# Shared mask buffer across the two phases, a re-banked attention-input tail split between the Scalar and Vector engines, and a shorter softmax-bias chain

A Trainium2 kernel in raw Bass, reviewed for correctness before it was run.

## The reference

~~~python
import numpy as np
import jax
import jax.numpy as jnp
def _softmax(x, axis=-1):
    return jax.nn.softmax(x, axis=axis)
def _gelu(x):
    return jax.nn.gelu(x, approximate=True)
def _silu(x):
    return jax.nn.silu(x)
def _sigmoid(x):
    return jax.nn.sigmoid(x)
def _layernorm(x, axis=-1, eps=1e-5):
    m = jnp.mean(x, axis=axis, keepdims=True)
    v = jnp.var(x, axis=axis, keepdims=True)
    return (x - m) / jnp.sqrt(v + eps)
def _scatter_add(tgt, idx, src, axis=0):
    return tgt.at[idx].add(src)
def _segment_sum(src, seg, n):
    return jax.ops.segment_sum(src, seg, n)
kernel_name = 'mk_adj_preln_d2_adj_128_79e8d4'
def setup_inputs(seed: int = 0):
    np.random.seed(seed)
    _w = jnp.asarray
    def _rec_inputs():
        import jax
        import jax.numpy as jnp
        _gk = jax.random.key(seed)
        x = -0.0005207 + 1.001 * jax.random.normal(jax.random.fold_in(_gk, 1), (8192, 128), jnp.float32)
        _w = (1.0 + jnp.arange(8192, dtype=jnp.float32)) ** -0.5
        _w = _w / _w.mean()
        _pij = jnp.clip(0.00390625 * _w[:, None] * _w[None, :], 0.0, 1.0)
        _a = jax.random.uniform(jax.random.fold_in(_gk, 2), (8192, 8192)) < _pij
        _a = jnp.logical_or(_a, jnp.eye(8192, dtype=bool))
        _af = _a.astype(jnp.float32)
        _af = _af * jax.random.uniform(jax.random.fold_in(_gk, 3), (8192, 8192), jnp.float32, 0.05, 1)
        adj = _af
        return x, adj
    x, adj = _rec_inputs()
    def _L0_gnn_setup():
        import jax, jax.numpy as jnp
        import numpy as np
        N = 16384
        IN_DIM = 128
        OUT_DIM = 128
        def _message(X, A, W):
            deg = jnp.sum(A, axis=1, keepdims=True)
            A_norm = A / jnp.where(deg > 0, deg, 1.0)
            return A_norm @ X @ W
        key = jax.random.key(seed)
        k1, k2, k3, k4 = jax.random.split(key, 4)
        X = jax.random.normal(k1, (N, IN_DIM), dtype=jnp.float32)
        A = jax.random.uniform(k2, (N, N), dtype=jnp.float32)
        W_in = jax.random.normal(k3, (IN_DIM, OUT_DIM), dtype=jnp.float32) / np.sqrt(IN_DIM)
        W_out = jax.random.normal(k4, (IN_DIM, OUT_DIM), dtype=jnp.float32) / np.sqrt(IN_DIM)
        return {'X': X, 'A': A, 'W_in': W_in, 'W_out': W_out}
    _L0_gnn_all = _L0_gnn_setup()
    _L0_gnn_in = {k: v for k, v in _L0_gnn_all.items() if k in ('W_in', 'W_out', )}
    del _L0_gnn_all
    def _L1_gnn_setup():
        import jax, jax.numpy as jnp
        import numpy as np
        NEG = -9000000000000000.0
        ALPHA = 0.2
        key = jax.random.key(seed)
        k1, k2, k3, k4, k5 = jax.random.split(key, 5)
        N, F_in, F_out = (8192, 128, 128)
        x = jax.random.normal(k1, (N, F_in), dtype=jnp.float32)
        adj = jax.random.randint(k2, (N, N), 0, 2).astype(jnp.float32)
        W = jax.random.normal(k3, (F_in, F_out), dtype=jnp.float32) * (1.0 / np.sqrt(F_in))
        a1 = jax.random.normal(k4, (F_out,), dtype=jnp.float32) * (1.0 / np.sqrt(2 * F_out))
        a2 = jax.random.normal(k5, (F_out,), dtype=jnp.float32) * (1.0 / np.sqrt(2 * F_out))
        a_bias = jnp.zeros((1,), dtype=jnp.float32)
        return {'x': x, 'adj': adj, 'W': W, 'a1': a1, 'a2': a2, 'a_bias': a_bias}
    _L1_gnn_all = _L1_gnn_setup()
    _L1_gnn_in = {k: v for k, v in _L1_gnn_all.items() if k in ('W', 'a1', 'a2', 'a_bias', )}
    del _L1_gnn_all
    return {
        "x": x,
        "adj": adj,
        "L0_gnn_W_in": _L0_gnn_in["W_in"],
        "L0_gnn_W_out": _L0_gnn_in["W_out"],
        "L1_gnn_W": _L1_gnn_in["W"],
        "L1_gnn_a1": _L1_gnn_in["a1"],
        "L1_gnn_a2": _L1_gnn_in["a2"],
        "L1_gnn_a_bias": _L1_gnn_in["a_bias"],
    }
def reference(x, adj, L0_gnn_W_in, L0_gnn_W_out, L1_gnn_W, L1_gnn_a1, L1_gnn_a2, L1_gnn_a_bias):
    import jax
    import jax.numpy as jnp
    def _L0_gnn_ref(X, A, W_in, W_out):
        import jax, jax.numpy as jnp
        import numpy as np
        N = 16384
        IN_DIM = 128
        OUT_DIM = 128
        def _message(X, A, W):
            deg = jnp.sum(A, axis=1, keepdims=True)
            A_norm = A / jnp.where(deg > 0, deg, 1.0)
            return A_norm @ X @ W
        X_in = _message(X, A, W_in)
        X_out = _message(X, A.T, W_out)
        return X_in + X_out
    def _L1_gnn_ref(x, adj, W, a1, a2, a_bias):
        import jax, jax.numpy as jnp
        import numpy as np
        NEG = -9000000000000000.0
        ALPHA = 0.2
        h = x @ W
        s1 = h @ a1
        s2 = h @ a2
        e = jax.nn.leaky_relu(s1[:, None] + s2[None, :] + a_bias[0], negative_slope=ALPHA)
        e = jnp.where(adj > 0, e, NEG)
        attention = jax.nn.softmax(e, axis=1)
        return attention @ h
    h = jnp.maximum(_layernorm(x, axis=-1), 0.0)
    x = x + _L0_gnn_ref(h, adj, L0_gnn_W_in, L0_gnn_W_out)
    h = jnp.maximum(_layernorm(x, axis=-1), 0.0)
    x = x + _L1_gnn_ref(h, adj, L1_gnn_W, L1_gnn_a1, L1_gnn_a2, L1_gnn_a_bias)
    return x
_drawn_inputs = setup_inputs
def setup_inputs(seed=0):
    import zlib
    import numpy as np
    out = dict(_drawn_inputs(seed))
    spreads = {}
    factors = {}
    for name, (base, spread) in spreads.items():
        noise = np.random.default_rng([zlib.crc32(name.encode()), seed]).standard_normal(out[name].shape)
        drawn = base * np.exp(spread * noise) if base else spread * noise
        out[name] = jnp.asarray(drawn.astype(out[name].dtype))
    for name, factor in factors.items():
        out[name] = (out[name] * factor).astype(out[name].dtype)
    return out
~~~

## The kernel before

This version passed the check below.

Parts that the change does not touch are left out, as marked.

~~~python
from contextlib import ExitStack
import concourse.bass as bass
from concourse import mybir
F32 = mybir.dt.float32
F32R = mybir.dt.float32r
U8 = mybir.dt.uint8
ALU = mybir.AluOpType
ACT = mybir.ActivationFunctionType
AX_X = mybir.AxisListType.X
P = 128
EPS = 1e-5
SLOPE = 0.2
CAP = float(2.0 ** 90)
def graph_layers(nc, x, adj, w_in, w_out, w_att, a1, a2, a_bias, out):
    N, D = x.shape
    assert D == P
    NT = N // P
    IT = 4
    ROWS = IT * P
    IB = N // ROWS
    JT = 8
    COLS = JT * P
    CB = N // COLS
    STEPS = CB * IB
    SUB = JT // 2
    LNT = 8
    assert SUB == IT and CB * LNT == NT and IB == 2 * CB
    x_rows = x.rearrange("(c t p) d -> c p t d", p=P, t=LNT)
    adj_v = adj.rearrange("(b t p) (c w) -> b c p t w", t=IT, p=P, w=COLS)
    mask_dram = nc.dram_tensor("mask_scratch", (IB, P, NT, ROWS), U8, kind="Internal").ap()
    out_rows = out.rearrange("(b t p) d -> b p t d", t=IT, p=P)
    with ExitStack() as whole:
        def keep(name, shape, dt=F32):
            return whole.enter_context(nc.sbuf_tensor(name, shape, dt))
        in_sum = keep("in_sum", [P, N])
        out_sum = keep("out_sum", [P, N])
        row_parts = keep("row_parts", [P, NT, CB])
        col_parts = keep("col_parts", [P, NT, IB])
        ident = keep("ident", [P, P])
        table_probe = keep("table_probe", [P, 1])
        eps = keep("eps", [P, 1])
        stats = keep("stats", [P, LNT, 6])
        moments = keep("moments", [P, LNT, 2])
        std = keep("std", [P, LNT])
        rstd0 = keep("rstd0", [P, LNT])
        newton = keep("newton", [P, LNT])
        rstd = keep("rstd", [P, LNT])
        shift = keep("shift", [P, LNT])
        win = keep("win", [P, D])
        wout = keep("wout", [P, D])
        watt = keep("watt", [P, D + 1])
        a1col = keep("a1col", [P, 1])
        a2col = keep("a2col", [P, 1])
        bias = keep("bias", [P, 1])
        weights_loaded = whole.enter_context(nc.semaphore("weights_loaded"))
        waits_done = whole.enter_context(nc.semaphore("waits_done"))
        def wait_alone(eng, sem, value):
            eng.wait_ge(sem, value)
            eng.sem_inc(waits_done, 1)
        STATS_CHAIN, FACTORS_CHAIN = 2, 5
        def norm_stats(dve, row_tile, chain, before, stats_ready, half_ready=None):
            HALF = LNT // 2
            for t in range(LNT):
                if half_ready and t % HALF == 0:
                    half_ready(t // HALF)
                ins = dve.bn_stats(stats[:, t, :], row_tile(t))
                if t % HALF == HALF - 1:
                    ins.then_inc(chain, 1)
            for t in range(LNT):
                if t % HALF == 0:
                    wait_alone(dve, chain, before + t // HALF + 1)
                ins = dve.bn_aggr(moments[:, t, :], stats[:, t, :])
            ins.then_inc(stats_ready, 1)
        def norm_root(act, c, stats_ready, sqrt_done):
            act.wait_ge(stats_ready, c + 1)
            nc.scalar.activation(std[:, :], moments[:, :, 1], ACT.Sqrt, bias=eps[:, 0:1]).then_inc(sqrt_done, 1)
        def norm_factors(dve, chain, before, factors_ready):
            dve.reciprocal(rstd0[:, :], std[:, :]).then_inc(chain, 1)
            dve.wait_ge(chain, before + 1)
            dve.tensor_tensor(newton[:, :], rstd0[:, :], rstd0[:, :], ALU.mult).then_inc(chain, 1)
            dve.wait_ge(chain, before + 2)
            dve.scalar_tensor_tensor(out=newton[:, :], in0=moments[:, :, 1], scalar=EPS,
                                     in1=newton[:, :], op0=ALU.add, op1=ALU.mult).then_inc(chain, 1)
            dve.wait_ge(chain, before + 3)
            dve.tensor_scalar(newton[:, :], newton[:, :], -0.5, 1.5, ALU.mult, ALU.add).then_inc(chain, 1)
            dve.wait_ge(chain, before + 4)
            dve.tensor_tensor(rstd[:, :], rstd0[:, :], newton[:, :], ALU.mult).then_inc(chain, 1)
            dve.wait_ge(chain, before + 5)
            dve.scalar_tensor_tensor(out=shift[:, :], in0=moments[:, :, 0], scalar=-1.0,
                                     in1=rstd[:, :], op0=ALU.mult, op1=ALU.mult).then_inc(factors_ready, 1)
        with ExitStack() as ctx:
            def sb(name, shape, dt=F32):
                return ctx.enter_context(nc.sbuf_tensor(name, shape, dt))
            def sem(name):
                return ctx.enter_context(nc.semaphore(name))
            h0 = sb("h0", [P, N])
            a_tile = sb("a_tile", [P, 2, IT, COLS])
            lie_hi = sb("lie_hi", [P, 2, COLS], F32R)
            lie_lo = sb("lie_lo", [P, 2, COLS], F32R)
            turn_hi = sb("turn_hi", [P, 2, 2, ROWS], F32R)
            turn_lo = sb("turn_lo", [P, 2, 2, ROWS], F32R)
            mask = sb("mask", [P, 2, JT, ROWS], U8)
            rowh_hi = sb("rowh_hi", [P, 2, ROWS], F32R)
            rowh_lo = sb("rowh_lo", [P, 2, ROWS], F32R)
            colh_hi = sb("colh_hi", [P, COLS], F32R)
            colh_lo = sb("colh_lo", [P, COLS], F32R)
            turned = ctx.enter_context(nc.psum_tensor("turned", [P, 2, 2, ROWS], F32))
            acc_in = ctx.enter_context(nc.psum_tensor("acc_in", [P, 2, ROWS], F32))
            acc_out = ctx.enter_context(nc.psum_tensor("acc_out", [P, 2, COLS // 2], F32))
            TURN_SLOTS = LIE_SLOTS = ACC_SLOTS = 2
            LIE_CREDIT = 2 * SUB
            MASK_CREDIT = 16
            NORM_STATS, NORM_ROOT, NORM_FACTORS = (0, 1), (0, 3), (0, 4)
            NORM_TILES = {(0, 6): (0, 1), (1, 0): (2, 3), (1, 2): (4, 5), (1, 4): (6, 7)}
            ORDER = [(True, 0), (True, 1), (False, 0), (False, 1), (True, 2), (False, 2), (True, 3), (False, 3)]
            x_loaded = [sem(f"x_loaded{c}") for c in range(CB)]
            a_loaded = [sem(f"a_loaded{i}") for i in range(2)]
            mask_stored = [sem(f"mask_stored{i}") for i in range(2)]
            ident_zero = sem("ident_zero")
            ident_ready = sem("ident_ready")
            eps_ready = sem("eps_ready")
            sum_cleared = sem("sum_cleared")
            ln_chain = sem("ln_chain")
            stats_ready = sem("stats_ready")
            sqrt_done = sem("sqrt_done")
            factors_ready = sem("factors_ready")
            h0_ready = sem("h0_ready")
# ... lines 128 to 148 left out
            def _(sp):
                def load(b, c, par):
                    sp.dma_start(a_tile[:, par, :, :], adj_v[b, c]).then_inc(a_loaded[par], 16)
                def store_mask(n, b, c, par):
                    wait_alone(sp, mask_done, TURN_SLOTS + SUB * (n + 1))
                    sp.dma_start(mask_dram[b, :, bass.ds(c * JT, JT), :], mask[:, par, :, :]) \
                        .then_inc(mask_stored[par], 16)
                def load_x(c):
                    sp.dma_start(out_sum[:, bass.ts(c, LNT * P)].rearrange("p (t d) -> p t d", d=P), x_rows[c]) \
# ... lines 158 to 164 left out
                for dst, src in weights:
                    sp.dma_start(dst, src).then_inc(weights_loaded, 16)
                with sp.Fori(1, STEPS // 2) as g:
                    for par in range(2):
                        n = 2 * g + par
                        sp.wait_ge(turned_done, SUB * (n - 1))
                        wait_alone(sp, lie_ready, SUB * (n - 1))
                        load(n & (IB - 1), n // IB, par)
                        store_mask(n - 2, (n - 2) & (IB - 1), (n - 2) // IB, par)
                for par in range(2):
                    store_mask(STEPS - 2 + par, IB - 2 + par, CB - 1, par)
                for par in range(2):
                    sp.wait_ge(mask_stored[par], MASK_CREDIT + 16 * (STEPS // 2))
            @block.tensor
            def _(pe):
                def turn(n, u, par):
                    m = SUB * n + u
                    pe.wait_ge(turn_ready, m + 1)
                    for k in range(2):
                        for t in range(IT):
                            ins = pe.transpose(turned[:, u % 2, k, bass.ts(t, P)],
                                               a_tile[:, par, t, bass.ts(2 * u + k, P)], ident[:, :])
                    ins.then_inc(turned_done, 1)
                def lying_product(n, u, par, first):
                    pe.wait_ge(lie_ready, SUB * n + u + 1)
                    hi, lo = (h[:, par, bass.ts(u, P)] for h in (rowh_hi, rowh_lo))
                    s = u % 2
                    for i, (h, a) in enumerate(((hi, lie_hi), (hi, lie_lo), (lo, lie_hi))):
# ... lines 193 to 197 left out
                def turned_product(n, u, par, c):
# ... lines 199 to 207 left out
                    ins.then_inc(turn_used, 1)
                def pair(c, p, first):
                    for par in range(2):
                        n = IB * c + 2 * p + par
# ... lines 212 to 234 left out
            def _(act):
                act.wait_ge(eps_ready, 1)
                nc.scalar.activation(table_probe[:, :], eps[:, :], ACT.Sqrt)
                def normalise(c, tiles):
                    act.wait_ge(factors_ready, c + 1)
                    for t in tiles:
# ... lines 241 to 249 left out
                def copy_in(n, b, par):
                    act.wait_ge(turn_used, TURN_SLOTS + SUB * (n + 1))
                    nc.scalar.copy(in_sum[:, bass.ts(b, ROWS)], acc_in[:, par, :]).then_inc(in_added, 1)
                def pair(c, p, norm=None, copies=False, first=False, save=None):
                    for par in range(2):
                        n = IB * c + 2 * p + par
# ... lines 256 to 294 left out
            def _(dve):
                dve.memset(eps[:, :], EPS).then_inc(eps_ready, 1)
                dve.sem_inc(turn_ready, TURN_SLOTS)
                dve.sem_inc(in_added, ACC_SLOTS)
# ... lines 299 to 301 left out
                def layer_factors(c):
                    dve.wait_ge(sqrt_done, c + 1)
                    norm_factors(dve, ln_chain, (STATS_CHAIN + FACTORS_CHAIN) * c + STATS_CHAIN,
                                 factors_ready)
                def add_in(n, b, par):
                    dve.wait_ge(turn_used, TURN_SLOTS + SUB * (n + 1))
                    rows = in_sum[:, bass.ts(b, ROWS)]
                    dve.tensor_tensor(rows, acc_in[:, par, :], rows, ALU.add).then_inc(in_added, 1)
                def pair(c, p, norm=None, adds=True):
                    for par in range(2):
                        n = IB * c + 2 * p + par
                        for item, (lying, u) in enumerate(ORDER):
# ... lines 314 to 330 left out
                            if u == 0:
                                dve.wait_ge(mask_stored[par], MASK_CREDIT + 16 * ((IB // 2) * c + p))
                            dve.tensor_scalar(mask[:, par, 2 * u:2 * u + 2, :].rearrange("p a b -> p (a b)"),
                                              turn_hi[:, s, :, :].rearrange("p a b -> p (a b)").bitcast(F32),
                                              0.0, None, ALU.is_gt).then_inc(mask_done, 1)
                            if u == 1 and adds:
                                add_in(n - 1, (2 * p + par + IB - 1) & (IB - 1), 1 - par)
# ... lines 338 to 353 left out
            def _(pool):
# ... lines 355 to 358 left out
                for par in range(2):
                    pool.sem_inc(mask_stored[par], MASK_CREDIT)
                nc.gpsimd.memset(ident[:, :], 0.0).then_inc(ident_zero, 1)
                pool.wait_ge(ident_zero, 1)
                nc.gpsimd.affine_select(out=ident[:, :], in_=ident[:, :], compare_op=ALU.not_equal, fill=1.0,
                                        base=0, pattern=[[-1, P]], channel_multiplier=1).then_inc(ident_ready, 1)
                nc.gpsimd.memset(in_sum[:, bass.ts(IB - 1, ROWS)], 0.0).then_inc(sum_cleared, 1)
                def split_rows(n, b, par):
                    pool.wait_ge(lie_used, LIE_CREDIT + SUB * (n - 1))
# ... lines 368 to 392 left out
        with ExitStack() as ctx:
            def sb(name, shape, dt=F32):
                return ctx.enter_context(nc.sbuf_tensor(name, shape, dt))
            def sem(name):
                return ctx.enter_context(nc.semaphore(name))
            DE = D + 1
            SUBS = NT // 2
            CH = 8
            CHUNKS = NT // CH
            CSUB = CH // 2
            x1 = sb("x1", [P, NT, D])
            hv = sb("hv", [P, NT, DE])
            watt_t = sb("watt_t", [P, D])
            a1wide = sb("a1wide", [P, P])
            wa1 = sb("wa1", [P, P])
            ones = sb("ones", [P, P])
            mean_w = sb("mean_w", [P, P])
# ... lines 410 to 412 left out
            inverse = sb("inverse", [P, 2, NT])
            z_in = sb("z_in", [P, 2, ROWS])
            z_out = sb("z_out", [P, 2, ROWS])
            hn = sb("hn", [P, 2, ROWS])
            hn_t = sb("hn_t", [P, 2, ROWS])
            h_sum = sb("h_sum", [P, IT, DE])
            h_mean = sb("h_mean", [P, D])
            top_part = sb("top_part", [P, 1])
            top_one = sb("top_one", [1, 1])
            top = sb("top", [P, 1])
            w_bias = sb("w_bias", [P, 1])
            v_bias = sb("v_bias", [P, 1])
            top_b = sb("top_b", [P, 1])
            c_bias = sb("c_bias", [P, 1])
            minus1 = sb("minus1", [P, 1])
            w_col = sb("w_col", [P, NT])
            v_col = sb("v_col", [P, NT])
            c_row = sb("c_row", [P, 2, ROWS])
            m_tile = sb("m_tile", [P, 2, CH, ROWS], U8)
            r_tile = sb("r_tile", [P, 2, 2, ROWS])
            p_tile = sb("p_tile", [P, 4, 2, ROWS])
            empty = sb("empty", [P, IT])
            denom = sb("denom", [P, IT])
            invden = sb("invden", [P, IT])
            y = sb("y", [P, 2, IT, D])
            bank = [ctx.enter_context(nc.psum_tensor(f"bank{i}", [P, 512], F32)) for i in range(8)]
# ... lines 439 to 479 left out
            R_SLOTS, P_SLOTS = 2, 4
            TURN_LAG, ATTEND_LAG = 4, 5
            PEELED = 6
# ... lines 483 to 485 left out
            def _(sp):
                for c in range(CB):
                    sp.dma_start(x1[:, bass.ts(c, LNT), :], x_rows[c]).then_inc(x_loaded[c], 16)
                def load_z(c, par):
                    sp.dma_start(z_in[:, par, :], in_sum[:, bass.ts(c, ROWS)]).then_inc(z_loaded[par], 16)
                    sp.dma_start(z_out[:, par, :], out_sum[:, bass.ts(c, ROWS)]).then_inc(z_loaded[par], 16)
                for par in range(2):
                    load_z(PEELED + par, par)
                with sp.Fori(PEELED // 2 + 1, IB // 2) as g:
                    for par in range(2):
                        wait_alone(sp, projected, 2 * g + par - 1)
                        load_z(2 * g + par, par)
                def load_mask(b, chunk, s):
                    sp.dma_start(m_tile[:, s, :, :], mask_dram[b, :, bass.ds(chunk * CH, CH), :]) \
                        .then_inc(m_loaded[s], 16)
                load_mask(0, 0, 0)
                load_mask(0, 1, 1)
                with sp.Fori(1, IB * CHUNKS // 2) as g:
                    for s in range(2):
                        n = 2 * g + s
                        wait_alone(sp, p_ready, R_SLOTS + CSUB * (n - 1))
                        load_mask(n // CHUNKS, n & (CHUNKS - 1), s)
            @block.tensor
            def _(pe):
                def project(c, par, rows_in, rows_out):
                    pe.wait_ge(x1_ready, c + 1)
                    for t in range(IT):
                        pe.matmul(bank[par][:, bass.ts(t, D)], rows_in[:, bass.ts(t, P)], win[:, :],
                                  start=True, stop=True)
                        ins = pe.matmul(bank[2 + par][:, bass.ts(t, D)], rows_out[:, bass.ts(t, P)], wout[:, :],
                                        start=True, stop=True)
                    ins.then_inc(projected, 1)
                def turn_hn(c, par):
                    pe.wait_ge(hn_ready, 2 + c + 1)
                    for t in range(IT):
                        ins = pe.transpose(bank[4][:, bass.ts(t, P)], hn[:, par, bass.ts(t, P)], ident[:, :])
                    ins.then_inc(hn_turned, 1)
                def attend_inputs(c, par):
                    pe.wait_ge(hn_t_ready, c + 1)
                    pe.wait_ge(h_saved, c + 1)
                    pe.matmul(bank[5][:, 0:ROWS], wa1[:, :], hn_t[:, par, :], start=True, stop=True)
                    for t in range(IT):
                        ins = pe.matmul(bank[6 + t // 2][:, bass.ts(t % 2, DE)], hn_t[:, par, bass.ts(t, P)],
                                        watt[:, :], start=True, stop=True)
                    ins.then_inc(h_done, 1)
                def attend_weights():
                    pe.transpose(bank[5][:, 0:D], watt[:, 0:D], ident[:, :]).then_inc(watt_turned, 1)
                    pe.wait_ge(watt_t_ready, 1)
                    pe.wait_ge(a1wide_ready, 1)
                    pe.matmul(bank[6][:, 0:P], watt_t[:, :], a1wide[:, :], start=True, stop=True)
                    pe.matmul(bank[7][:, 0:1], watt_t[:, :], a2col[:, :], start=True, stop=True).then_inc(wa_done, 1)
                    pe.wait_ge(wa_ready, 2)
                pe.wait_ge(weights_loaded, 16 * len(weights))
                for c in range(PEELED):
                    if c == 2:
                        attend_weights()
                    rows = bass.ts(c, ROWS)
                    project(c, c % 2, in_sum[:, rows], out_sum[:, rows])
                    if c >= ATTEND_LAG:
                        attend_inputs(c - ATTEND_LAG, (c - ATTEND_LAG) % 2)
                    if c >= TURN_LAG:
                        turn_hn(c - TURN_LAG, (c - TURN_LAG) % 2)
                with pe.Fori(PEELED // 2, IB // 2) as g:
                    for par in range(2):
                        c = 2 * g + par
                        pe.wait_ge(z_loaded[par], 32 * (g - PEELED // 2 + 1))
                        project(c, par, z_in[:, par, :], z_out[:, par, :])
                        attend_inputs(c - ATTEND_LAG, (par + ATTEND_LAG) % 2)
                        turn_hn(c - TURN_LAG, (par + TURN_LAG) % 2)
                for c in range(IB, IB + ATTEND_LAG):
                    attend_inputs(c - ATTEND_LAG, (c - ATTEND_LAG) % 2)
                    if c - TURN_LAG < IB:
                        turn_hn(c - TURN_LAG, (c - TURN_LAG) % 2)
                pe.wait_ge(top_chain, 1)
                pe.transpose(bank[0][0:1, 0:P], top_part[:, :], ident[:, :]).then_inc(top_turned, 1)
                pe.wait_ge(top_chain, 2)
                pe.matmul(bank[1][:, 0:1], ones[0:1, :], top_one[:, :], start=True, stop=True).then_inc(top_spread, 1)
                def mean_row():
                    pe.wait_ge(sum_done, IB + 1)
                    for t in range(IT):
                        ins = pe.matmul(bank[IT][:, 0:D], mean_w[:, :], h_sum[:, t, 0:D], start=(t == 0), stop=(t == IT - 1))
                    ins.then_inc(mean_done, 1)
                def chunk(b, ch, s, par, first):
                    for i in range(CSUB):
                        j = ch * CSUB + i
# ... lines 571 to 578 left out
                        ins.then_inc(p_used, 1)
                def row_block(g, par, first=False):
                    b = 2 * g + par
                    pe.wait_ge(acc_free, b + 1)
# ... lines 583 to 587 left out
                    with pe.Fori(1, CHUNKS // 2) as cp:
                        for s in range(2):
                            pe.wait_ge(hv_ready, 2 * cp + s + 1)
                            chunk(b, 2 * cp + s, s, par, False)
                pe.wait_ge(top_chain, 3)
                row_block(0, 0, True)
                row_block(0, 1)
                with pe.Fori(1, IB // 2) as g:
# ... lines 596 to 598 left out
            def _(act):
                def normalise(g):
                    act.wait_ge(factors_ready, g + 1)
                    for t in range(LNT):
                        ins = nc.scalar.activation(hn[:, t // IT, bass.ts(t % IT, P)], x1[:, LNT * g + t, :], ACT.Relu,
                                                   bias=shift[:, t:t + 1], scale=rstd[:, t:t + 1])
                        if t % IT == IT - 1:
                            ins.then_inc(hn_ready, 1)
                def copy_turned(c, par):
                    act.wait_ge(hn_turned, c + 1)
                    nc.scalar.copy(hn_t[:, par, :], bank[4][:, :]).then_inc(hn_t_ready, 1)
                def save(c):
                    act.wait_ge(h_done, c + 1)
                    nc.scalar.copy(in_sum[:, bass.ts(c, ROWS)], bank[5][:, :])
                    for half in range(2):
                        ins = nc.scalar.copy(hv[:, bass.ds(c * IT + 2 * half, 2), :],
                                             bank[6 + half][:, 0:2 * DE].rearrange("p (t d) -> p t d", d=DE))
                    ins.then_inc(h_saved, 1)
                act.wait_ge(watt_turned, 1)
                nc.scalar.copy(watt_t[:, :], bank[5][:, 0:D]).then_inc(watt_t_ready, 1)
                act.wait_ge(wa_done, 1)
                nc.scalar.copy(wa1[:, :], bank[6][:, 0:P]).then_inc(wa_ready, 1)
                nc.scalar.copy(watt[:, D:DE], bank[7][:, 0:1]).then_inc(wa_ready, 1)
                norm_root(act, 0, stats_ready, sqrt_done)
                normalise(0)
                norm_root(act, 1, stats_ready, sqrt_done)
                copy_turned(0, 0)
                save(0)
                copy_turned(1, 1)
                with act.Fori(PEELED // 2, IB // 2) as g:
                    for par in range(2):
                        c = 2 * g + par
                        if par == 0:
                            normalise(g - TURN_LAG // 2)
                            norm_root(act, g - 1, stats_ready, sqrt_done)
                        save(c - ATTEND_LAG)
                        copy_turned(c - TURN_LAG, par)
                for c in range(IB, IB + ATTEND_LAG):
                    if c - TURN_LAG < IB and c % 2 == 0:
                        normalise((c - TURN_LAG) // 2)
                    if c == IB:
                        norm_root(act, IB // 2 - 1, stats_ready, sqrt_done)
                    if c == IB + ATTEND_LAG - 1:
                        nc.scalar.activation(table_probe[:, :], eps[:, :], ACT.Exp)
                    save(c - ATTEND_LAG)
                    if c - TURN_LAG < IB:
                        copy_turned(c - TURN_LAG, c % 2)
                s2 = hv[:, :, D]
                act.wait_ge(top_chain, 6)
                nc.scalar.activation(w_col[:, :], s2, ACT.Exp, bias=w_bias[:, 0:1], scale=1 - SLOPE).then_inc(w_ready, 1)
                nc.scalar.activation(v_col[:, :], s2, ACT.Exp, bias=v_bias[:, 0:1], scale=SLOPE).then_inc(v_ready, 1)
                def c_of(b, par):
                    nc.scalar.activation(c_row[:, par, :], in_sum[:, bass.ts(b, ROWS)], ACT.Exp,
                                         bias=c_bias[:, 0:1], scale=1 - SLOPE).then_inc(c_raw, 1)
                def chunk(b, ch, s, par):
                    for i in range(CSUB):
                        j = ch * CSUB + i
                        act.wait_ge(p_ready, b * SUBS + j + 1)
                        for half in range(2):
                            ins = nc.scalar.activation(r_tile[:, i % 2, half, :], c_row[:, par, :], ACT.Relu,
                                                       bias=minus1[:, 0:1], scale=w_col[:, bass.ds(2 * j + half, 1)])
                        ins.then_inc(r_ready, 1)
                c_of(0, 0)
                act.wait_ge(w_ready, 1)
                with act.Fori(0, IB // 2) as g:
                    for par in range(2):
                        b = 2 * g + par
                        act.wait_ge(c_ready, b + 1)
                        chunk(b, 0, 0, par)
                        c_of((b + 1) & (IB - 1), 1 - par)
                        with act.Fori(1, CHUNKS) as ch:
                            chunk(b, ch, 0, par)
            @block.vector
            def _(dve):
                dve.memset(minus1[:, :], -1.0)
                dve.memset(ones[:, :], 1.0)
                dve.memset(mean_w[:, :], 1.0 / N).then_inc(consts, 1)
                dve.sem_inc(x1_ready, 2)
                dve.sem_inc(hn_ready, 2)
                dve.sem_inc(h_saved, 1)
# ... lines 679 to 682 left out
                dve.wait_ge(weights_loaded, 16 * len(weights))
                dve.tensor_scalar(a1wide[:, :], ones[:, :], a1col[:, 0:1], None, ALU.mult).then_inc(a1wide_ready, 1)
                dve.tensor_reduce(degree[:, 0, :], row_parts[:, :, :], AX_X, ALU.add)
                dve.tensor_reduce(degree[:, 1, :], col_parts[:, :, :], AX_X, ALU.add).then_inc(deg_chain, 1)
                dve.wait_ge(deg_chain, 1)
                dve.tensor_scalar(positive[:, :, :], degree[:, :, :], 0.0, None, ALU.is_gt).then_inc(deg_chain, 1)
                dve.wait_ge(deg_chain, 2)
                dve.tensor_tensor(guarded[:, :, :], degree[:, :, :], positive[:, :, :], ALU.mult).then_inc(deg_chain, 1)
                dve.wait_ge(deg_chain, 3)
                dve.scalar_tensor_tensor(out=guarded[:, :, :].rearrange("p a b -> p (a b)"),
                                         in0=guarded[:, :, :].rearrange("p a b -> p (a b)"), scalar=1.0,
                                         in1=positive[:, :, :].rearrange("p a b -> p (a b)"),
                                         op0=ALU.add, op1=ALU.subtract).then_inc(deg_chain, 1)
                dve.wait_ge(deg_chain, 4)
                dve.reciprocal(inverse[:, :, :], guarded[:, :, :]).then_inc(deg_chain, 1)
                dve.wait_ge(deg_chain, 5)
                def add_share(c, par, direction):
# ... lines 700 to 708 left out
                    if direction == 1:
                        ins.then_inc(x1_ready, 1)
                def residual(g):
                    for par in range(2):
                        dve.wait_ge(projected, 2 * g + par + 1)
                        add_share(2 * g + par, par, 0)
                        add_share(2 * g + par, par, 1)
                def factors(g, first=False):
                    norm_stats(dve, lambda t: x1[:, 2 * g * IT + t, :], stats_chain, STATS_CHAIN * g, stats_ready,
                               lambda par: wait_alone(dve, x1_ready, 2 + 2 * g + par + 1))
                    if not first:
                        dve.wait_ge(hn_ready, 2 + 2 * g)
                    dve.wait_ge(sqrt_done, g + 1)
                    norm_factors(dve, factors_chain, FACTORS_CHAIN * g, factors_ready)
                for g in range(PEELED // 2):
                    dve.wait_ge(x_loaded[g], 16)
                    residual(g)
                    factors(g, g == 0)
                for c in range(PEELED // 2, CB):
                    dve.wait_ge(x_loaded[c], 16)
                with dve.Fori(PEELED // 2, IB // 2) as g:
                    residual(g)
                    factors(g)
                dve.wait_ge(h_saved, 1 + IB)
                dve.tensor_reduce(top_part[:, :], hv[:, :, D], AX_X, ALU.max).then_inc(top_chain, 1)
                dve.wait_ge(top_turned, 1)
                dve.tensor_reduce(top_one[:, :], bank[0][0:1, 0:P], AX_X, ALU.max).then_inc(top_chain, 1)
                dve.wait_ge(top_spread, 1)
                dve.tensor_copy(top[:, :], bank[1][:, 0:1]).then_inc(top_chain, 1)
                dve.wait_ge(top_chain, 3)
                dve.tensor_scalar(w_bias[:, :], top[:, :], SLOPE - 1, None, ALU.mult)
                dve.tensor_scalar(v_bias[:, :], top[:, :], -SLOPE, None, ALU.mult).then_inc(top_chain, 1)
                dve.tensor_tensor(top_b[:, :], top[:, :], bias[:, :], ALU.add).then_inc(top_chain, 1)
                dve.wait_ge(top_chain, 5)
                dve.tensor_scalar(c_bias[:, :], top_b[:, :], 1 - SLOPE, None, ALU.mult).then_inc(top_chain, 1)
                def cap(b, par):
                    dve.wait_ge(c_raw, b + 1)
                    dve.tensor_scalar(c_row[:, par, :], c_row[:, par, :], CAP, None, ALU.min).then_inc(c_ready, 1)
                def chunk(b, ch, s):
                    for i in range(CSUB):
                        q = b * SUBS + ch * CSUB + i
                        k = (s * CSUB + i) % P_SLOTS
                        dve.wait_ge(r_ready, q + 1)
                        dve.wait_ge(p_used, q + 1)
                        dve.scalar_tensor_tensor(out=p_tile[:, k, :, :].rearrange("p a b -> p (a b)"),
                                                 in0=r_tile[:, i % 2, :, :].rearrange("p a b -> p (a b)"), scalar=1.0,
                                                 in1=m_tile[:, s, 2 * i:2 * i + 2, :].rearrange("p a b -> p (a b)"),
                                                 op0=ALU.add, op1=ALU.mult).then_inc(p_ready, 1)
                EVAC = 3
                def finish(b, par):
                    dve.wait_ge(p_used, P_SLOTS + SUBS * (b + 1))
                    for t in range(IT):
                        ins = dve.tensor_scalar(empty[:, t:t + 1], bank[IT * par + t][:, D:DE], 0.0, None, ALU.is_equal)
                    ins.then_inc(evac_chain, 1)
                    dve.wait_ge(evac_chain, EVAC * b + 1)
                    for t in range(IT):
                        ins = dve.tensor_tensor(denom[:, t:t + 1], bank[IT * par + t][:, D:DE], empty[:, t:t + 1], ALU.add)
                    ins.then_inc(evac_chain, 1)
                    dve.wait_ge(evac_chain, EVAC * b + 2)
# ... lines 768 to 779 left out
                    ins.then_inc(y_ready, 1)
                def row_block(g, par, first):
                    b = 2 * g + par
                    for s in range(2):
# ... lines 784 to 794 left out
                dve.wait_ge(mean_done, 1)
                dve.tensor_copy(h_mean[:, :], bank[IT][:, 0:D]).then_inc(acc_free, 1)
                row_block(0, 1, False)
                with dve.Fori(1, IB // 2) as g:
# ... lines 799 to 802 left out
            def _(pool):
                pool.sem_inc(p_used, P_SLOTS)
                nc.gpsimd.memset(h_sum[:, :, :], 0.0).then_inc(sum_done, 1)
                def add_h(c):
                    pool.wait_ge(h_saved, 1 + c + 1)
                    wait_alone(pool, sum_done, c + 1)
                    nc.gpsimd.tensor_tensor(h_sum[:, :, :], h_sum[:, :, :], hv[:, bass.ds(c * IT, IT), :],
                                            ALU.add).then_inc(sum_done, 1)
                with pool.Fori(0, IB - 1) as c:
                    add_h(c)
                pool.wait_ge(v_ready, 1)
                for ch in range(CHUNKS):
                    if ch == 1:
# ... lines 816 to 820 left out
                    nc.gpsimd.tensor_tensor(hv[:, at, 0:D], hv[:, at, 0:D], v.broadcast_to([P, CH, D]), ALU.mult)
                    nc.gpsimd.tensor_copy(hv[:, at, D:DE], v).then_inc(hv_ready, 1)
                def store(g, par):
                    b = 2 * g + par
# ... lines 825 to 831 left out
_INS = ["x", "adj", "L0_gnn_W_in", "L0_gnn_W_out", "L1_gnn_W", "L1_gnn_a1", "L1_gnn_a2", "L1_gnn_a_bias"]
def kernel(**inputs):
# ... lines 834 to 839 left out
    for name in _INS:
        a = _np.ascontiguousarray(inputs[name])
        arrays[f"in_{name}_dram"] = a
        args.append(nc.dram_tensor(f"in_{name}_dram", a.shape, _mybir.dt.from_np(a.dtype), kind="ExternalInput").ap())
    out = nc.dram_tensor("out_0_dram", inputs["x"].shape, _mybir.dt.float32, kind="ExternalOutput").ap()
# ... lines 845 to 848 left out
~~~

## The change

The change shortens the handover between the two layers and the end of the attention-input stage. The uint8 mask buffer now lives through both phases, so the first phase need not drain its last mask stores; the Sync engine waits for them just before the first mask load. In the tail, banks 0 to 3, which the projections have finished with, take alternate transposes and attention products, and the Vector engine saves three of the last four blocks beside the Scalar engine. The softmax biases are computed straight from the PSUM maximum, and the `v_col` exponential moves behind the first `c_of`.

~~~diff
--- before.py
+++ after.py
@@ -35,8 +35,9 @@
         in_sum = keep("in_sum", [P, N])
         out_sum = keep("out_sum", [P, N])
         row_parts = keep("row_parts", [P, NT, CB])
         col_parts = keep("col_parts", [P, NT, IB])
+        mask = keep("mask", [P, 2, JT, ROWS], U8)
         ident = keep("ident", [P, P])
         table_probe = keep("table_probe", [P, 1])
         eps = keep("eps", [P, 1])
         stats = keep("stats", [P, LNT, 6])
@@ -51,8 +52,10 @@
         watt = keep("watt", [P, D + 1])
         a1col = keep("a1col", [P, 1])
         a2col = keep("a2col", [P, 1])
         bias = keep("bias", [P, 1])
+        mask_stored = [whole.enter_context(nc.semaphore(f"mask_stored{i}")) for i in range(2)]
+        MASK_CREDIT = 16
         weights_loaded = whole.enter_context(nc.semaphore("weights_loaded"))
         waits_done = whole.enter_context(nc.semaphore("waits_done"))
         def wait_alone(eng, sem, value):
             eng.wait_ge(sem, value)
@@ -98,9 +101,8 @@
             lie_hi = sb("lie_hi", [P, 2, COLS], F32R)
             lie_lo = sb("lie_lo", [P, 2, COLS], F32R)
             turn_hi = sb("turn_hi", [P, 2, 2, ROWS], F32R)
             turn_lo = sb("turn_lo", [P, 2, 2, ROWS], F32R)
-            mask = sb("mask", [P, 2, JT, ROWS], U8)
             rowh_hi = sb("rowh_hi", [P, 2, ROWS], F32R)
             rowh_lo = sb("rowh_lo", [P, 2, ROWS], F32R)
             colh_hi = sb("colh_hi", [P, COLS], F32R)
             colh_lo = sb("colh_lo", [P, COLS], F32R)
@@ -108,15 +110,13 @@
             acc_in = ctx.enter_context(nc.psum_tensor("acc_in", [P, 2, ROWS], F32))
             acc_out = ctx.enter_context(nc.psum_tensor("acc_out", [P, 2, COLS // 2], F32))
             TURN_SLOTS = LIE_SLOTS = ACC_SLOTS = 2
             LIE_CREDIT = 2 * SUB
-            MASK_CREDIT = 16
             NORM_STATS, NORM_ROOT, NORM_FACTORS = (0, 1), (0, 3), (0, 4)
             NORM_TILES = {(0, 6): (0, 1), (1, 0): (2, 3), (1, 2): (4, 5), (1, 4): (6, 7)}
             ORDER = [(True, 0), (True, 1), (False, 0), (False, 1), (True, 2), (False, 2), (True, 3), (False, 3)]
             x_loaded = [sem(f"x_loaded{c}") for c in range(CB)]
             a_loaded = [sem(f"a_loaded{i}") for i in range(2)]
-            mask_stored = [sem(f"mask_stored{i}") for i in range(2)]
             ident_zero = sem("ident_zero")
             ident_ready = sem("ident_ready")
             eps_ready = sem("eps_ready")
             sum_cleared = sem("sum_cleared")
@@ -172,10 +172,8 @@
                         load(n & (IB - 1), n // IB, par)
                         store_mask(n - 2, (n - 2) & (IB - 1), (n - 2) // IB, par)
                 for par in range(2):
                     store_mask(STEPS - 2 + par, IB - 2 + par, CB - 1, par)
-                for par in range(2):
-                    sp.wait_ge(mask_stored[par], MASK_CREDIT + 16 * (STEPS // 2))
             @block.tensor
             def _(pe):
                 def turn(n, u, par):
                     m = SUB * n + u
@@ -396,9 +394,9 @@
             def sem(name):
                 return ctx.enter_context(nc.semaphore(name))
             DE = D + 1
             SUBS = NT // 2
-            CH = 8
+            CH = JT
             CHUNKS = NT // CH
             CSUB = CH // 2
             x1 = sb("x1", [P, NT, D])
             hv = sb("hv", [P, NT, DE])
@@ -418,18 +416,15 @@
             h_sum = sb("h_sum", [P, IT, DE])
             h_mean = sb("h_mean", [P, D])
             top_part = sb("top_part", [P, 1])
             top_one = sb("top_one", [1, 1])
-            top = sb("top", [P, 1])
             w_bias = sb("w_bias", [P, 1])
             v_bias = sb("v_bias", [P, 1])
-            top_b = sb("top_b", [P, 1])
             c_bias = sb("c_bias", [P, 1])
             minus1 = sb("minus1", [P, 1])
             w_col = sb("w_col", [P, NT])
             v_col = sb("v_col", [P, NT])
             c_row = sb("c_row", [P, 2, ROWS])
-            m_tile = sb("m_tile", [P, 2, CH, ROWS], U8)
             r_tile = sb("r_tile", [P, 2, 2, ROWS])
             p_tile = sb("p_tile", [P, 4, 2, ROWS])
             empty = sb("empty", [P, IT])
             denom = sb("denom", [P, IT])
@@ -495,12 +490,14 @@
                     for par in range(2):
                         wait_alone(sp, projected, 2 * g + par - 1)
                         load_z(2 * g + par, par)
                 def load_mask(b, chunk, s):
-                    sp.dma_start(m_tile[:, s, :, :], mask_dram[b, :, bass.ds(chunk * CH, CH), :]) \
+                    sp.dma_start(mask[:, s, :, :], mask_dram[b, :, bass.ds(chunk * CH, CH), :]) \
                         .then_inc(m_loaded[s], 16)
-                load_mask(0, 0, 0)
-                load_mask(0, 1, 1)
+                for s in range(2):
+                    sp.wait_ge(mask_stored[s], MASK_CREDIT + 16 * (STEPS // 2))
+                for s in range(2):
+                    load_mask(0, s, s)
                 with sp.Fori(1, IB * CHUNKS // 2) as g:
                     for s in range(2):
                         n = 2 * g + s
                         wait_alone(sp, p_ready, R_SLOTS + CSUB * (n - 1))
@@ -514,19 +511,19 @@
                                   start=True, stop=True)
                         ins = pe.matmul(bank[2 + par][:, bass.ts(t, D)], rows_out[:, bass.ts(t, P)], wout[:, :],
                                         start=True, stop=True)
                     ins.then_inc(projected, 1)
-                def turn_hn(c, par):
+                def turn_hn(c, par, turned=4):
                     pe.wait_ge(hn_ready, 2 + c + 1)
                     for t in range(IT):
-                        ins = pe.transpose(bank[4][:, bass.ts(t, P)], hn[:, par, bass.ts(t, P)], ident[:, :])
+                        ins = pe.transpose(bank[turned][:, bass.ts(t, P)], hn[:, par, bass.ts(t, P)], ident[:, :])
                     ins.then_inc(hn_turned, 1)
-                def attend_inputs(c, par):
+                def attend_inputs(c, par, saved, first=5):
                     pe.wait_ge(hn_t_ready, c + 1)
-                    pe.wait_ge(h_saved, c + 1)
-                    pe.matmul(bank[5][:, 0:ROWS], wa1[:, :], hn_t[:, par, :], start=True, stop=True)
+                    pe.wait_ge(h_saved, 1 + saved)
+                    pe.matmul(bank[first][:, 0:ROWS], wa1[:, :], hn_t[:, par, :], start=True, stop=True)
                     for t in range(IT):
-                        ins = pe.matmul(bank[6 + t // 2][:, bass.ts(t % 2, DE)], hn_t[:, par, bass.ts(t, P)],
+                        ins = pe.matmul(bank[first + 1 + t // 2][:, bass.ts(t % 2, DE)], hn_t[:, par, bass.ts(t, P)],
                                         watt[:, :], start=True, stop=True)
                     ins.then_inc(h_done, 1)
                 def attend_weights():
                     pe.transpose(bank[5][:, 0:D], watt[:, 0:D], ident[:, :]).then_inc(watt_turned, 1)
@@ -541,22 +538,28 @@
                         attend_weights()
                     rows = bass.ts(c, ROWS)
                     project(c, c % 2, in_sum[:, rows], out_sum[:, rows])
                     if c >= ATTEND_LAG:
-                        attend_inputs(c - ATTEND_LAG, (c - ATTEND_LAG) % 2)
+                        attend_inputs(c - ATTEND_LAG, (c - ATTEND_LAG) % 2, c - ATTEND_LAG)
                     if c >= TURN_LAG:
                         turn_hn(c - TURN_LAG, (c - TURN_LAG) % 2)
                 with pe.Fori(PEELED // 2, IB // 2) as g:
                     for par in range(2):
                         c = 2 * g + par
                         pe.wait_ge(z_loaded[par], 32 * (g - PEELED // 2 + 1))
                         project(c, par, z_in[:, par, :], z_out[:, par, :])
-                        attend_inputs(c - ATTEND_LAG, (par + ATTEND_LAG) % 2)
+                        attend_inputs(c - ATTEND_LAG, (par + ATTEND_LAG) % 2, c - ATTEND_LAG)
                         turn_hn(c - TURN_LAG, (par + TURN_LAG) % 2)
-                for c in range(IB, IB + ATTEND_LAG):
-                    attend_inputs(c - ATTEND_LAG, (c - ATTEND_LAG) % 2)
-                    if c - TURN_LAG < IB:
-                        turn_hn(c - TURN_LAG, (c - TURN_LAG) % 2)
+                attend_inputs(IB - 5, 1, IB - 5)
+                turn_hn(IB - 4, 0)
+                pe.wait_ge(x1_ready, 2 + IB)
+                turn_hn(IB - 3, 1, turned=0)
+                attend_inputs(IB - 4, 0, IB - 4)
+                turn_hn(IB - 2, 0)
+                attend_inputs(IB - 3, 1, IB - 4, first=1)
+                turn_hn(IB - 1, 1, turned=0)
+                attend_inputs(IB - 2, 0, IB - 3)
+                attend_inputs(IB - 1, 1, IB - 2, first=1)
                 pe.wait_ge(top_chain, 1)
                 pe.transpose(bank[0][0:1, 0:P], top_part[:, :], ident[:, :]).then_inc(top_turned, 1)
                 pe.wait_ge(top_chain, 2)
                 pe.matmul(bank[1][:, 0:1], ones[0:1, :], top_one[:, :], start=True, stop=True).then_inc(top_spread, 1)
@@ -603,17 +606,17 @@
                         ins = nc.scalar.activation(hn[:, t // IT, bass.ts(t % IT, P)], x1[:, LNT * g + t, :], ACT.Relu,
                                                    bias=shift[:, t:t + 1], scale=rstd[:, t:t + 1])
                         if t % IT == IT - 1:
                             ins.then_inc(hn_ready, 1)
-                def copy_turned(c, par):
+                def copy_turned(c, par, turned=4):
                     act.wait_ge(hn_turned, c + 1)
-                    nc.scalar.copy(hn_t[:, par, :], bank[4][:, :]).then_inc(hn_t_ready, 1)
-                def save(c):
+                    nc.scalar.copy(hn_t[:, par, :], bank[turned][:, :]).then_inc(hn_t_ready, 1)
+                def save(c, first=5):
                     act.wait_ge(h_done, c + 1)
-                    nc.scalar.copy(in_sum[:, bass.ts(c, ROWS)], bank[5][:, :])
+                    nc.scalar.copy(in_sum[:, bass.ts(c, ROWS)], bank[first][:, :])
                     for half in range(2):
                         ins = nc.scalar.copy(hv[:, bass.ds(c * IT + 2 * half, 2), :],
-                                             bank[6 + half][:, 0:2 * DE].rearrange("p (t d) -> p t d", d=DE))
+                                             bank[first + 1 + half][:, 0:2 * DE].rearrange("p (t d) -> p t d", d=DE))
                     ins.then_inc(h_saved, 1)
                 act.wait_ge(watt_turned, 1)
                 nc.scalar.copy(watt_t[:, :], bank[5][:, 0:D]).then_inc(watt_t_ready, 1)
                 act.wait_ge(wa_done, 1)
@@ -632,22 +635,23 @@
                             normalise(g - TURN_LAG // 2)
                             norm_root(act, g - 1, stats_ready, sqrt_done)
                         save(c - ATTEND_LAG)
                         copy_turned(c - TURN_LAG, par)
-                for c in range(IB, IB + ATTEND_LAG):
-                    if c - TURN_LAG < IB and c % 2 == 0:
-                        normalise((c - TURN_LAG) // 2)
-                    if c == IB:
-                        norm_root(act, IB // 2 - 1, stats_ready, sqrt_done)
-                    if c == IB + ATTEND_LAG - 1:
-                        nc.scalar.activation(table_probe[:, :], eps[:, :], ACT.Exp)
-                    save(c - ATTEND_LAG)
-                    if c - TURN_LAG < IB:
-                        copy_turned(c - TURN_LAG, c % 2)
+                normalise(IB // 2 - 2)
+                norm_root(act, IB // 2 - 1, stats_ready, sqrt_done)
+                save(IB - 5)
+                copy_turned(IB - 4, 0)
+                copy_turned(IB - 3, 1, turned=0)
+                normalise(IB // 2 - 1)
+                act.wait_ge(h_done, IB - 3)
+                copy_turned(IB - 2, 0)
+                act.wait_ge(h_done, IB - 2)
+                copy_turned(IB - 1, 1, turned=0)
+                nc.scalar.activation(table_probe[:, :], eps[:, :], ACT.Exp)
+                save(IB - 1, first=1)
                 s2 = hv[:, :, D]
-                act.wait_ge(top_chain, 6)
+                act.wait_ge(top_chain, 3)
                 nc.scalar.activation(w_col[:, :], s2, ACT.Exp, bias=w_bias[:, 0:1], scale=1 - SLOPE).then_inc(w_ready, 1)
-                nc.scalar.activation(v_col[:, :], s2, ACT.Exp, bias=v_bias[:, 0:1], scale=SLOPE).then_inc(v_ready, 1)
                 def c_of(b, par):
                     nc.scalar.activation(c_row[:, par, :], in_sum[:, bass.ts(b, ROWS)], ACT.Exp,
                                          bias=c_bias[:, 0:1], scale=1 - SLOPE).then_inc(c_raw, 1)
                 def chunk(b, ch, s, par):
@@ -658,8 +662,9 @@
                             ins = nc.scalar.activation(r_tile[:, i % 2, half, :], c_row[:, par, :], ACT.Relu,
                                                        bias=minus1[:, 0:1], scale=w_col[:, bass.ds(2 * j + half, 1)])
                         ins.then_inc(r_ready, 1)
                 c_of(0, 0)
+                nc.scalar.activation(v_col[:, :], s2, ACT.Exp, bias=v_bias[:, 0:1], scale=SLOPE).then_inc(v_ready, 1)
                 act.wait_ge(w_ready, 1)
                 with act.Fori(0, IB // 2) as g:
                     for par in range(2):
                         b = 2 * g + par
@@ -728,20 +733,24 @@
                     dve.wait_ge(x_loaded[c], 16)
                 with dve.Fori(PEELED // 2, IB // 2) as g:
                     residual(g)
                     factors(g)
+                for c, first in ((IB - 4, 5), (IB - 3, 1), (IB - 2, 5)):
+                    dve.wait_ge(h_done, c + 1)
+                    dve.tensor_copy(in_sum[:, bass.ts(c, ROWS)], bank[first][:, :])
+                    for half in range(2):
+                        ins = dve.tensor_copy(hv[:, c * IT + 2 * half:c * IT + 2 * half + 2, :],
+                                              bank[first + 1 + half][:, 0:2 * DE].rearrange("p (t d) -> p t d", d=DE))
+                    ins.then_inc(h_saved, 1)
                 dve.wait_ge(h_saved, 1 + IB)
                 dve.tensor_reduce(top_part[:, :], hv[:, :, D], AX_X, ALU.max).then_inc(top_chain, 1)
                 dve.wait_ge(top_turned, 1)
                 dve.tensor_reduce(top_one[:, :], bank[0][0:1, 0:P], AX_X, ALU.max).then_inc(top_chain, 1)
                 dve.wait_ge(top_spread, 1)
-                dve.tensor_copy(top[:, :], bank[1][:, 0:1]).then_inc(top_chain, 1)
-                dve.wait_ge(top_chain, 3)
-                dve.tensor_scalar(w_bias[:, :], top[:, :], SLOPE - 1, None, ALU.mult)
-                dve.tensor_scalar(v_bias[:, :], top[:, :], -SLOPE, None, ALU.mult).then_inc(top_chain, 1)
-                dve.tensor_tensor(top_b[:, :], top[:, :], bias[:, :], ALU.add).then_inc(top_chain, 1)
-                dve.wait_ge(top_chain, 5)
-                dve.tensor_scalar(c_bias[:, :], top_b[:, :], 1 - SLOPE, None, ALU.mult).then_inc(top_chain, 1)
+                top = bank[1][:, 0:1]
+                dve.tensor_scalar(w_bias[:, :], top, SLOPE - 1, None, ALU.mult)
+                dve.tensor_scalar(v_bias[:, :], top, -SLOPE, None, ALU.mult)
+                dve.tensor_scalar(c_bias[:, :], top, bias[:, 0:1], 1 - SLOPE, ALU.add, ALU.mult).then_inc(top_chain, 1)
                 def cap(b, par):
                     dve.wait_ge(c_raw, b + 1)
                     dve.tensor_scalar(c_row[:, par, :], c_row[:, par, :], CAP, None, ALU.min).then_inc(c_ready, 1)
                 def chunk(b, ch, s):
@@ -751,9 +760,9 @@
                         dve.wait_ge(r_ready, q + 1)
                         dve.wait_ge(p_used, q + 1)
                         dve.scalar_tensor_tensor(out=p_tile[:, k, :, :].rearrange("p a b -> p (a b)"),
                                                  in0=r_tile[:, i % 2, :, :].rearrange("p a b -> p (a b)"), scalar=1.0,
-                                                 in1=m_tile[:, s, 2 * i:2 * i + 2, :].rearrange("p a b -> p (a b)"),
+                                                 in1=mask[:, s, 2 * i:2 * i + 2, :].rearrange("p a b -> p (a b)"),
                                                  op0=ALU.add, op1=ALU.mult).then_inc(p_ready, 1)
                 EVAC = 3
                 def finish(b, par):
                     dve.wait_ge(p_used, P_SLOTS + SUBS * (b + 1))
~~~

## The check

The check is the build for the chip, then a run in the instruction-level simulator with its race detector on. The run must end, and the outputs must be finite and agree with the reference within bounds. The ways it can end:

A. it passes
B. a data race: two accesses to the same memory (SBUF, PSUM or DRAM) that nothing orders, a PSUM bank conflict among them
C. a semaphore race: a wait that different increments can meet, or an increment or clear that is not ordered with a wait and can change what the wait sees
D. deadlock or hang: instructions wait on each other for ever, whether the build finds the cycle, the simulator stops, or the run times out
E. NaN or inf turns up in an output or on the way
F. wrong values: finite, but they differ from the reference by more than the check allows
G. a read of memory that was never written or still holds another tile's data, or an access out of bounds
H. the build refuses the kernel: no space, an operand or instruction that the hardware rules do not allow, or a check of the builder such as low-precision accumulation
I. the chip stops the program with an error

## The review, before the run

Constants: IB = 16, NT = 64, STEPS = 128, IT = 4. `Fori` excludes its end, since `pe.Fori(PEELED // 2, IB // 2)` must stop at block 15.

**Mask handover: safe.** Each `mask_stored[par]` receives 16 of credit plus 64 stores of 16, which is 1040. The phase-two wait `MASK_CREDIT + 16 * (STEPS // 2)` is also 1040, the full total. It precedes the first load into `mask` and the first read of `mask_dram`. Buffer and semaphores live in `whole`, so a store in flight never sees its memory reallocated. Phase one's footprint is unchanged.

**Tail PSUM banks: safe.**
- `pe.wait_ge(x1_ready, 2 + IB)` needs 18 = 2 + 16, so every residual has read banks 0 to 3.
- Bank 4: turn 14 follows attend 12, which waited `hn_t_ready` 13, so copy 12 is done.
- Bank 0: turn 15 follows attend 13, which waited 14, so copy 13 is done.
- Banks 5 to 7: attend 12 waits `h_saved` 13 (save 11); attend 14 waits 14 (save 12).
- Banks 1 to 3: attend 15 waits 15 (save 13).
- The top transpose and broadcast use banks 0 and 1 after `top_chain` 1, hence after all saves.

**`hn` and `hn_t` reuse: safe.** `normalise(7)` follows `copy_turned(13)`, which proves turns 12 and 13 are done. `copy_turned(14)` and `copy_turned(15)` follow `h_done` 13 and 14, so attends 12 and 13 have read their slots.

**Deadlock: none found.** Turn 14 needs `normalise(7)`, which needs `factors(7)`; that needs `normalise(6)` and `norm_root(7)`, both earlier on the Scalar engine. Vector save 12 comes after `factors(7)`, and attend 14 waits for it without a cycle.

**Top chain: safe.** Its increments are now `top_part`, `top_one` and `c_bias`. PE and the Scalar engine wait for 3, after all three in-order reads of `bank[1][:, 0:1]`. `(top + bias) * (1 - SLOPE)` is the old arithmetic. Moving `v_col` only delays Pool.

**`h_saved`: the place that deserves least trust.** All saves used to come from the Scalar engine, so the count named the blocks saved. Now saves 0 to 11 and 15 increment from the Scalar engine and saves 12, 13 and 14 from the Vector engine.

Saves 11 to 14 are still ordered. Attend 12 waits for save 11 before `h_done` 13 can release Vector save 12, and 12, 13 and 14 run in Vector order.

Saves 14 and 15 are not ordered:
- Vector save 14 waits only for `h_done` 15, from attend 14.
- `attend_inputs(IB - 1, 1, IB - 2, first=1)` waits `h_saved >= 1 + 14`, meaning saves 0 to 13. It may finish while save 14 still runs, because it uses other banks.
- Scalar `save(IB - 1, first=1)` then waits only for `h_done` 16 and increments `h_saved`.

From 15, either engine can therefore raise the count to 16.

Pool has exactly that threshold. `with pool.Fori(0, IB - 1) as c: add_h(c)` reaches c = 14 and executes `pool.wait_ge(h_saved, 1 + c + 1)`, which is 16. Save 15 can meet it with save 14 missing, and Pool would then read `hv` tiles 56 to 59 while the Vector engine writes them. The `sum_done` wait orders only Pool's own additions. `add_h(15)` and the Vector wait for 17 need every increment, so they are sound.

Likely timing hides this: save 14 starts before attend 15 ends, so the sums would probably be right. The ordering is still not enforced, and a detector should flag either the ambiguous wait or the `hv` access behind it. The wait comes first. A separate semaphore per saving engine, or making attend 15 wait for save 14, would close it.

**Numerics and layouts.** Vector copies have the same shapes and dtype as the Scalar ones. In-place `in_sum` overwrites follow the `z` loads through `projected` and `h_done`.

A 15%, B 22%, C 54%, D 3%, E 1%, F 2%, G 1%, H 2%, I 0%.

Forecast: C

## The result

The version failed with a semaphore race.

~~~text
SemaphoreRace: Activation (I-4300) increments semaphore 166:h_saved from 16 to 17 and is not ordered after Pool (I-5704)'s wait for it >= 16, which can be met by DVE (I-5069) (incremented it to 16) and also by this update: on hardware the wait may pass after either.
~~~

## The repair

A later version passed the same check. Against the failing version:

~~~diff
--- before.py
+++ after.py
@@ -641,18 +641,19 @@
                 save(IB - 5)
                 copy_turned(IB - 4, 0)
                 copy_turned(IB - 3, 1, turned=0)
                 normalise(IB // 2 - 1)
                 act.wait_ge(h_done, IB - 3)
                 copy_turned(IB - 2, 0)
                 act.wait_ge(h_done, IB - 2)
                 copy_turned(IB - 1, 1, turned=0)
                 nc.scalar.activation(table_probe[:, :], eps[:, :], ACT.Exp)
+                act.wait_ge(h_saved, 1 + IB - 1)
                 save(IB - 1, first=1)
                 s2 = hv[:, :, D]
                 act.wait_ge(top_chain, 3)
                 nc.scalar.activation(w_col[:, :], s2, ACT.Exp, bias=w_bias[:, 0:1], scale=1 - SLOPE).then_inc(w_ready, 1)
                 def c_of(b, par):
                     nc.scalar.activation(c_row[:, par, :], in_sum[:, bass.ts(b, ROWS)], ACT.Exp,
                                          bias=c_bias[:, 0:1], scale=1 - SLOPE).then_inc(c_raw, 1)
                 def chunk(b, ch, s, par):
                     for i in range(CSUB):
~~~

## Why

**The fault.** Two engines raise the semaphore `h_saved` without an order between their last increments, and Pool waits on a count between them.

`h_saved` starts from a credit of 1, `dve.sem_inc(h_saved, 1)`, and each of the 16 block saves adds 1, so it ends at 17. Before the change all saves ran on the Scalar engine in block order, so a count of 1 + k meant blocks 0 to k − 1.

After the change the Scalar engine saves blocks 0 to 11 and 15. The Vector engine saves 12, 13 and 14 in the new loop `for c, first in ((IB - 4, 5), (IB - 3, 1), (IB - 2, 5)):`.

Saves 11 to 14 remain ordered. `attend_inputs(IB - 4, 0, IB - 4)` waits for `h_saved` of 13, that is save 11, before it can release save 12. Saves 12 to 14 follow each other on one engine.

Saves 14 and 15 do not. Save 14 waits only for `h_done` of 15. `attend_inputs(IB - 1, 1, IB - 2, first=1)` waits for `h_saved` of 15, so it needs saves 0 to 13 and not save 14. `save(IB - 1, first=1)` then waits only for `h_done` of 16. With the count at 15, either save may take it to 16.

Pool's loop `with pool.Fori(0, IB - 1) as c:` reaches c = 14 and runs `pool.wait_ge(h_saved, 1 + c + 1)`, which is 16. It then reads `hv[:, bass.ds(c * IT, IT), :]`, tiles 56 to 59, which save 14 writes.

**The message.** The Scalar engine's saves 0 to 11, all ordered before the Vector saves, take the count from 1 to 13, so its increment from 16 to 17 is save 15. The Vector engine's increment to 16 is then its last, save 14. In the simulated run save 14 came first. The detector objects because the other order was also allowed, in which case Pool could pass with block 14 unsaved.

**The repair.** It is one line, `act.wait_ge(h_saved, 1 + IB - 1)`, placed before `save(IB - 1, first=1)`. It holds save 15 until the count is 16, and without save 15 the count reaches 16 only through save 14. Pool's wait for 16 again means blocks 0 to 14.

This cures the fault: the bad order can no longer occur. It adds no cycle, because save 14 needs attend 14, which waits for `copy_turned(IB - 2, 0)`, earlier on the Scalar engine, and for save 12, and nothing on that path waits for save 15. The repaired version passed.

**What has nothing to do with it.** The shared `mask` and the moved `mask_stored` wait, the alternate banks, the shortened `top_chain` and the later `v_col` all stayed as they were in the passing version. The Vector saves stayed too; only the missing order was wrong.

**Not settled.** No run shows save 15 overtaking save 14. What the order costs in time is not shown. The lines that use `h_mean` after its copy are left out, so how far a wrong `h_sum` would reach the output is open.

## On a chip

On a chip the fault could do harm: if save 15 finished before save 14, Pool could add `hv` tiles 56 to 59 into `h_sum` before the Vector engine had written them, and the mean in `h_mean` would then be wrong without an error. This rests on the code, and on the Trainium skill's page "Trainium Architecture — The Big Picture", which says that engines run in parallel and are ordered only through semaphores. Save 14 can start earlier, so the bad order is probably rare; not run.

## The review in hindsight

The review was right, in both the letter and the place. The deciding step was to stop reading `h_saved` as a number of blocks once two engines raised it, and to list which saves each wait implies.

It found that `attend_inputs(IB - 1, 1, IB - 2, first=1)` needs only saves 0 to 13, so "From 15, either engine can therefore raise the count to 16." It then looked for a waiter at exactly 16 and found Pool at c = 14. The tool's message names the same three parties: the Scalar increment, the Vector increment and Pool's wait. The review also expected the simulated order to be the harmless one, and the message's count of 16 to 17 agrees.

One small gap: it calls `add_h(15)` sound, but no such call is printed. It has to be inferred, for instance from `pe.wait_ge(sum_done, IB + 1)`.

Of its two proposed cures, making attend 15 wait for save 14 would hold back save 15 through `h_done`, much as the actual repair does on the Scalar engine; neither proposal was run.

## What to carry to other kernels

When work that increments one semaphore is split over two engines, list for every waiter which increments its count implies, not only how many. For a wait below the full total, check whether every increment it does not need is ordered behind the ones it needs. Look for waits on engines the change does not touch, as with Pool here. A wait on the shared count before the Scalar engine's last increment restored the order in this kernel.
